# A change to a kernel

A Trainium2 kernel in raw Bass. Each change is traced through the code before it is run; then its result is given, and at the end why.

## The inputs

From the reference program:

~~~python
kernel_name = 'mk_xattn_ffn_d4_seqx_r8_2a48ef'
~~~

The reference program's inputs, by name, type and shape:

~~~text
x: float32 [4, 512, 128]
ctx_1024: float32 [4, 77, 128]
mask_Bx1xSxS2_bk1: bool [4, 1, 512, 77]
mask_BxS2_ik0: int32 [4, 77]
mask_1x1xSxS2_bk0: bool [1, 1, 512, 77]
L0_xattn_Wq: float32 [128, 128]
L0_xattn_bq: float32 [128]
L0_xattn_Wk: float32 [128, 128]
L0_xattn_bk: float32 [128]
L0_xattn_Wv: float32 [128, 128]
L0_xattn_bv: float32 [128]
L0_xattn_Wo: float32 [128, 128]
L0_xattn_bo: float32 [128]
L0_ffn_ln_gamma: float32 [128]
L0_ffn_ln_beta: float32 [128]
L0_ffn_gate_w: float32 [8, 128]
L0_ffn_w1: float32 [8, 256, 128]
L0_ffn_w2: float32 [8, 128, 256]
L1_xattn_q_w: float32 [128, 128]
L1_xattn_q_b: float32 [128]
L1_xattn_k_w: float32 [128, 128]
L1_xattn_k_b: float32 [128]
L1_xattn_v_w: float32 [128, 128]
L1_xattn_v_b: float32 [128]
L1_ffn_Wg: float32 [8, 128, 512]
L1_ffn_Wu: float32 [8, 128, 512]
L1_ffn_Wd: float32 [8, 512, 128]
L2_xattn_Wq: float32 [128, 128]
L2_xattn_Wk: float32 [128, 128]
L2_xattn_Wv: float32 [128, 128]
L2_xattn_Wo: float32 [128, 128]
L2_ffn_w1_shared: float32 [128, 512]
L2_ffn_w2_shared: float32 [512, 128]
L2_ffn_w1_routed: float32 [8, 128, 512]
L2_ffn_w2_routed: float32 [8, 512, 128]
L2_ffn_w_router: float32 [128, 8]
L3_xattn_gamma_media: float32 [128]
L3_xattn_beta_media: float32 [128]
L3_xattn_gamma_lat: float32 [128]
L3_xattn_beta_lat: float32 [128]
L3_xattn_Wq: float32 [128, 1024]
L3_xattn_bq: float32 [1024]
L3_xattn_Wkv: float32 [128, 2048]
L3_xattn_bkv: float32 [2048]
L3_xattn_Wo: float32 [1024, 128]
L3_xattn_bo: float32 [128]
L3_ffn_gate_w: float32 [128, 8]
L3_ffn_w1: float32 [8, 128, 512]
L3_ffn_w3: float32 [8, 128, 512]
L3_ffn_w2: float32 [8, 512, 128]
~~~

## The kernel

This version passes the check below. Parts that the changes do not touch are left out, as marked.

~~~python
import concourse.bass as bass
from concourse import mybir
from contextlib import ExitStack
PHASES = 8
B, S, D = 4, 512, 128
KC = 77
P = 128
NT = B * S // P
TB = 4
NB = NT // TB
EPS = 1e-5
NE = 8
H, HD = 16, 8
HG = 4
NG = H // HG
GW = HG * KC
NCH = 3
CH = -(-GW // NCH)
GWP = NCH * CH
VC = HD + 1
NEG = -1e30
LH, LD = 8, 128
KEYS = S + KC
KP = KC + 1
KW = S + KP
# ... lines 26 to 32 stand in the diff
          f0, f1, f2, f3, xw, xcols, out):
    f32, f32r, bf16 = mybir.dt.float32, mybir.dt.float32r, mybir.dt.bfloat16
    i32, u8 = mybir.dt.int32, mybir.dt.uint8
    ALU = mybir.AluOpType
    ACT = mybir.ActivationFunctionType
    AX = mybir.AxisListType
    ds = bass.ds
    stack = ExitStack()
    with stack:
        def sb(name, shape, dt=f32):
            return stack.enter_context(nc.sbuf_tensor(name, shape, dt))
        def sem(name):
            return stack.enter_context(nc.semaphore(name))
        psum = stack.enter_context(nc.psum_tensor("psum", [P, 8 * 512], f32))
        def bank(n, width=512):
            return psum[:, n * 512:n * 512 + width]
        x = sb("x", [P, NT, D])
        xh = sb("xh", [P, NB * KW], f32r)
        xl = sb("xl", [P, NB * KW], f32r)
# ... lines 52 to 58 stand in the diff
        nhv = sb("nhv", [P, NT])
        seed = sb("seed", [P, NT], i32)
        rstd = sb("rstd", [P, NT])
        rtmp = sb("rtmp", [P, NT])
        rstd2 = sb("rstd2", [P, NT])
        ctxT = sb("ctxT", [P, B * KC])
        aw = sb("aw", [P, 11 * P])
        wqh = sb("wqh", [P, 3 * P], f32r)
# ... lines 67 to 89 stand in the diff
        m1f = shared[:, 1024:1024 + B * KC].rearrange("p (b k) -> p b k", k=KC)
        m2u = shared[:, 1536:1536 + TB * KC // 4].bitcast(u8).rearrange("p (t k) -> p t k", k=KC)
        shifted = [shared[:, s * NG * GW:(s + 1) * NG * GW].rearrange("p (g k) -> p g k", g=NG)
# ... lines 93 to 109 stand in the diff
        combs = [shared[:, s * NT * P:(s + 1) * NT * P] for s in range(3)]
        gw = sb("gw", [P, 3, NE])
# ... lines 112 to 130 left out
        xwT = shared[:, 4096:4096 + 3 * 512]
        crow = wraw[0:KC, 2048:2048 + B * D].rearrange("k (b d) -> k b d", b=B)
# ... lines 133 to 140 stand in the diff
        xprob = [shared[:, s * KW:s * KW + KEYS] for s in range(XS)]
        wsum = sb("wsum", [P, NT])
        comb = sb("comb", [P, NT, NE])
        combT = shared[0:NE, 0:NT * P]
        one_rows = sb("one_rows", [NT, P])
        comb_dram = [nc.dram_tensor(f"comb_dram{n}", [NE + 1, NT * P], f32, kind="Internal").ap() for n in range(3)]
        x_loaded, ctx_loaded, small_loaded = sem("x_loaded"), sem("ctx_loaded"), sem("small_loaded")
# ... lines 148 to 151 left out
        xn_ready, xT_ps, xh_done, xl_done = sem("xn_ready"), sem("xT_ps"), sem("xh_done"), sem("xl_done")
        x_done = sem("x_done")
        k_ps, k_free, kh_done, kl_done = sem("k_ps"), sem("k_free"), sem("kh_done"), sem("kl_done")
# ... lines 155 to 161 stand in the diff
        o_used, ont_ready, ot_done, out_ready, x_upd = (
            sem("o_used"), sem("ont_ready"), sem("ot_done"), sem("out_ready"), sem("x_upd"))
# ... lines 164 to 178 left out
        stats_done = sem("stats_done")
# ... lines 180 to 183 left out
            def link(self, ins):
                self.n += 1
                ins.then_inc(self.sem, 1)
                self.eng.wait_ge(self.sem, self.base + self.n)
            def enter(self, i, each):
                self.outer, self.each = self.base + self.n, each
                self.base, self.n = i * each + self.outer, 0
            def leave(self, times):
                assert self.n == self.each, (self.n, self.each)
                self.base, self.n = self.outer + times * self.each, 0
# ... lines 194 to 250 left out
        split_before = {item: sum(it[0] != "y" for it in in_order[:j]) for j, item in enumerate(in_order)}
        def score_tile(n):
            return 4 * (n // 5) + n % 5 if n < SLOTS and n % 5 < 4 else None
        def key_cols(b, t):
# ... lines 255 to 260 stand in the diff
            return ap.broadcast_to([n if d == at else size for d, size in enumerate(ap.shape)])
        @block.sync
        def _(sp):
            sp.dma_start(ctxT[:], ctx_t).then_inc(ctx_loaded, 16)
# ... lines 265 to 271 stand in the diff
            sp.dma_start(x[:], x_in.rearrange("b (t p) d -> p (b t) d", p=P)).then_inc(x_loaded, 16)
            sp.dma_start(gw[:], gates.rearrange("p (n e) -> p n e", n=3)).then_inc(late_loaded, 16)
            sp.dma_start(xc[:], xcols).then_inc(late_loaded, 16)
            sp.dma_start(crow, ctx_rows.rearrange("b k d -> k b d")).then_inc(late_loaded, 16)
# ... lines 276 to 282 stand in the diff
                if routed:
                    sp.wait_ge(consts, 1)
                    sp.dma_start(comb_dram[f.route][NE, :].rearrange("(a n) -> a n", n=P), one_rows[:]
                                 ).then_inc(comb_stored, 16)
                if f.index > 1:
                    sp.wait_ge(x_done, weights_free(f))
                else:
                    sp.wait_ge(cols_ps, 1)
                with sp.Fori(0, f.iters) as i:
                    for s in range(f.U):
                        sp.wait_ge(f.split, i * f.U + (s + 1))
# ... lines 294 to 298 left out
                    for s in range(f.U if routed else 0):
                        sp.wait_ge(f.y_used, i * f.NS + (s + 1) * NB)
                        sp.dma_start(combs[s],
                                     comb_dram[f.route][ds(i * f.U + s, 1), :].broadcast_to([P, NT * P])).then_inc(f.cb_in[s], 16)
            sp.wait_ge(x_done, len(phases))
            sp.dma_start(out.rearrange("b (t p) d -> p (b t) d", p=P), x[:]).then_inc(out_stored, 16)
            sp.wait_ge(out_stored, 16)
        @block.gpsimd
        def _(pool):
            st = Steps(pool, pool_step)
            g = nc.gpsimd
            g.memset(ident[:], 0.0)
# ... lines 311 to 330 stand in the diff
            st.link(g.affine_select(out=spread, in_=spread, compare_op=ALU.not_equal, fill=1.0, base=0,
                                    pattern=[[0, HG], [-1, KC]], channel_multiplier=1))
            for j in range(NCH):
                g.affine_select(out=cmask[:, j], in_=cmask[:, j], compare_op=ALU.is_ge, fill=0.0,
                                base=KC - 1 - CH * j, pattern=[[0, NG], [KC, HG]], channel_multiplier=-1)
            st.link(g.affine_select(out=tri[:], in_=tri[:], compare_op=ALU.is_ge, fill=0.0, base=-1,
                                    pattern=[[1, NE], [-1, NE]], channel_multiplier=0))
# ... lines 338 to 341 left out
            def clear_yacc(n):
                pool.wait_ge(xT_ps, NB * (n + 1))
                pool.sem_inc(pool_turn, 1)
                g.memset(yacc, 0.0).then_inc(yacc_zero, 1)
# ... lines 346 to 362 stand in the diff
                        pool.wait_ge(x_rec, m + 1)
                        g.tensor_scalar(xprob[m % XS], xprob[m % XS], xrd[:, z], 1.0, ALU.mult, ALU.mult
                                        ).then_inc(x_norm, 1)
                else:
                    for s in range(f.U):
                        pool.sem_inc(f.split, 1)
# ... lines 369 to 384 left out
        def _(act):
# ... lines 386 to 407 left out
            for n, (kind, f) in enumerate(phases):
# ... lines 409 to 418 left out
                if kind == "wide":
# ... lines 420 to 434 left out
                    def softmax(m):
                        u = m // 4
                        act.wait_ge(xs_max, m + 1)
                        if u >= 2:
                            act.wait_ge(xt_ready, 5 * (u - 1))
                        z = slice(m % XS, m % XS + 1)
                        o = 2 * (m % 2) * 512 + 512 - K0
                        a.activation(xprob[m % XS], psum[:, o:o + KEYS], ACT.Exp,
                                     bias=xnm[:, z], accum_out=xsum[:, z]).then_inc(x_exp, 1)
# ... lines 444 to 450 left out
                    def result(b):
# ... lines 452 to 454 left out
                        a.activation(act_out[b % 2][:], bank(7), ACT.Identity, bias=ycol[:]).then_inc(xo_done, 1)
                    for item in first_items:
                        high(item)
                    for n in range(SLOTS + ATTEND + 2):
# ... lines 459 to 462 left out
                        for item in slot_items[n]:
                            high(item)
                        if n >= ATTEND and (n - ATTEND) % (5 * LH) == 5 * LH - 1:
# ... lines 466 to 499 stand in the diff
                        a.activation(lexp[:], lsub[:], ACT.Exp).then_inc(lexp_ready, 1)
                        for b in range(NB):
# ... lines 502 to 508 left out
                    if f.gated:
                        act.sem_inc(f.g_used, 2)
                    with act.Fori(0, f.iters) as i:
# ... lines 512 to 519 left out
                        def high(k):
                            if f.gated:
                                act.wait_ge(f.hf_done, i * f.NK + (k + 3))
                            else:
                                act.wait_ge(f.g_used, i * f.NK + (k + 1))
                            act.wait_ge(f.h_used, i * f.NK + (f.NK + k - 3))
                            a.activation(hh[k % 4], h_bank(f, k), ACT.Copy).then_inc(f.hh_done, 1)
# ... lines 527 to 532 left out
        def _(dve):
# ... lines 534 to 538 left out
            for l, c in enumerate((0, 2, None)):
# ... lines 540 to 549 left out
                v.tensor_tensor(vall[:, l, :].rearrange("k (b d) -> k b d", b=B),
                                bank(1)[0:KC, :].rearrange("k (b d) -> k b d", b=B),
                                bcast(prows[0:KC, l, :], B, 1), ALU.add).then_inc(v_done, 1)
                dve.wait_ge(kh_done, l + 1)
                v.tensor_tensor(kl[:, l, :], kf, kh[:, l, :].bitcast(f32), ALU.subtract).then_inc(kl_done, 1)
            dve.wait_ge(wq_hi, 1)
            for l, c in enumerate((0, 4, 7)):
                ins = v.tensor_tensor(wql[:, l * P:(l + 1) * P], aw[:, c * P:(c + 1) * P],
# ... lines 558 to 571 stand in the diff
            dve.wait_ge(late_loaded, 48)
            st.link(v.tensor_scalar(gwg[:], gw[:, 0, :], pcols[:, 4:5], None, ALU.mult))
# ... lines 574 to 578 left out
            v.tensor_scalar(betaB[:], betaB[:], pcols[:, 5:6], None, ALU.mult).then_inc(gate_done, 1)
# ... lines 580 to 624 left out
            for n, (kind, f) in enumerate(phases):
# ... lines 626 to 663 left out
                    if b + 2 < NB:
                        normalise(b + 2)
# ... lines 666 to 672 stand in the diff
                            hi, lw = ((ah, al), (bh, bl))[j]
                            v.scalar_tensor_tensor(lw[:, c], bank(4 + 2 * r + j), 1.0 if j else LD ** -0.5,
# ... lines 675 to 749 stand in the diff
                        what, k, t = item
                        if what == "y":
                            dve.wait_ge(yT_ps, NB * FF[7] + k + 1)
                            xb = x[:, k * TB:(k + 1) * TB, :]
# ... lines 754 to 756 left out
                            dve.sem_inc(pj_lo, 1)
                            block_stats(k, NB * FF[7] + k + 1)
                            return
                        dve.wait_ge(pj_hi, split_before[item] + 1)
# ... lines 761 to 831 left out
                        def low(k):
                            if f.gated:
                                dve.wait_ge(f.g_used, i * f.NK + (k + 3))
                                dve.wait_ge(f.u_ready, i * f.NK + (k + 1))
                                v.tensor_tensor(h_bank(f, k), act_out[k % 2][:], h_bank(f, k), ALU.mult
                                                ).then_inc(f.hf_done, 1)
# ... lines 838 to 869 left out
        def _(pe):
            mm = nc.tensor.matmul
            def mm3(dst, lh, ll, rh, rl, start=True, stop=True):
                mm(dst, ll, rh, start=start, stop=False)
                mm(dst, lh, rl, start=False, stop=False)
                return mm(dst, lh, rh, start=False, stop=stop)
# ... lines 876 to 929 left out
            for n, (kind, f) in enumerate(phases):
                for b in range(NB):
                    pe.wait_ge(xn_ready, NB * n + b + 1)
                    for t in range(TB):
                        ins = nc.tensor.transpose(bank(b)[:, t * P:(t + 1) * P], xn[:, b * TB + t, :], ident[:])
                    ins.then_inc(xT_ps, 1)
# ... lines 936 to 1027 stand in the diff
                    def project(item):
                        what, k, t = item
                        j = place[item]
# ... lines 1031 to 1049 left out
                    def scores(m):
                        u, qt = m // 4, m % 4
                        b = u // LH
                        if qt == 0:
                            pe.wait_ge(pj_lo, place[("q", u, 0)] + 1)
                        if m >= 2:
                            pe.wait_ge(x_exp, m - 1)
                        q = slice(qt * P, (qt + 1) * P)
                        o = 2 * (m % 2)
                        for dst, c in ((bank(o)[:, 512 - K0:512], slice(b * KW, b * KW + K0)),
                                       (bank(o + 1, KW - K0), slice(b * KW + K0, (b + 1) * KW))):
                            ins = mm3(dst, wqx[u % 3][:, q], wqxl[u % 3][:, q], xh[:, c], xl[:, c])
                        ins.then_inc(xs_ready, 1)
                    def turn(k):
                        u, j = k // 5, k % 5
                        if j == 0:
                            pe.wait_ge(x_norm, 4 * u + 4)
                        if k >= 2:
                            pe.wait_ge(xt_lo, k - 1)
                        r = key_rows(j)
                        for qt in range(4):
                            ins = nc.tensor.transpose(
                                bank(5 + k % 2)[r, qt * P:(qt + 1) * P],
                                xprob[(4 * u + qt) % XS][:, j * P:j * P + r.stop], ident[:])
                        ins.then_inc(xt_ready, 1)
# ... lines 1075 to 1214 left out
~~~

## The check

Each version is built for the chip and then run in the instruction-level simulator with its race detector on. The run must end, and the outputs must be finite and agree with the reference within bounds. A version can fail by a data race, a semaphore race, a deadlock, NaN or inf, wrong values, a read of memory that it has not written, or a refusal by the build. The simulator fills memory that was never written with NaN and refuses most reads of bytes that still belong to an earlier tile.

## Change 1, to the kernel above

~~~diff
--- before.py
+++ after.py
@@ -26,7 +26,7 @@
 K0 = 296
 NU = LH * NB
 XS = 8
-CREDIT = 4096
+KS = 96
 class Experts:
     pass
 def build(nc, x_in, ctx_t, ctx_rows, mask0, mask1, mask2, attn_w, cols, rows, gates,
@@ -52,7 +52,6 @@
         xn = sb("xn", [P, NT, D])
         ident = sb("ident", [P, P])
         identb = sb("identb", [P, P], bf16)
-        ones_row = sb("ones_row", [1, P])
         stats = sb("stats", [P, NT, 6])
         mv = sb("mv", [P, NT, 2])
         vpe = sb("vpe", [P, NT])
@@ -67,23 +66,21 @@
         wql = sb("wql", [P, 3 * P], f32r)
         pcols = sb("pcols", [P, 8])
         prows = sb("prows", [P, 3, D])
-        worow = sb("worow", [1, D])
-        kh = sb("kh", [P, 3, B * KC], f32r)
-        kl = sb("kl", [P, 3, B * KC], f32r)
+        bo = sb("bo", [P, D])
+        k3 = sb("k3", [P, 3 * NG * B * KC], f32r)
         vall = sb("vall", [KC, 3, B * D])
-        hmask = sb("hmask", [P, H])
+        hm32 = sb("hm32", [KS, HG])
         cmask = sb("cmask", [CH, NCH, NG, HG])
         spreadp = sb("spreadp", [KC, GWP])
         spread = spreadp[:, 0:GW].rearrange("k (h c) -> k h c", h=HG)
         kb = sb("kb", [P, 10 * S], f32r)
-        kbh = [kb[:, s * H * KC:(s + 1) * H * KC] for s in range(2)]
-        kbl = [kb[:, (2 + s) * H * KC:(3 + s) * H * KC] for s in range(2)]
+        kst = kb[0:KS, 0:B * NG * GW].rearrange("r (b g h k) -> r b g h k", b=B, g=NG, h=HG)
         vx = [sb(f"vx{s}", [CH, NCH, H, VC]) for s in range(2)]
-        qh = [sb(f"qh{s}", [P, S], f32r) for s in range(2)]
-        ql = [sb(f"ql{s}", [P, S], f32r) for s in range(2)]
-        maskneg = sb("maskneg", [P, 3, NT, KC], bf16)
+        qh = sb("qh", [P, S], f32r)
+        ql = sb("ql", [P, S], f32r)
+        maskneg = sb("maskneg", [P, NT + 2 * TB, KC], bf16)
         seen = sb("seen", [P, B])
-        smax = sb("smax", [P, 2, HG])
+        smax = sb("smax", [P, 2, 2 * HG])
         shared = sb("shared", [P, 3 * NT * P])
         m0u = shared[:, 0:NT * KC // 4].bitcast(u8).rearrange("p (t k) -> p t k", k=KC)
         m1i = shared[:, 512:512 + B * KC].bitcast(i32).rearrange("p (b k) -> p b k", k=KC)
@@ -93,17 +90,18 @@
                    for s in range(2)]
         probs = [shared[:, 2 * NG * GW + s * NG * GWP:2 * NG * GW + (s + 1) * NG * GWP]
                  .rearrange("p (g k) -> p g k", g=NG) for s in range(2)]
-        pT = [sb(f"pT{s}", [CH, NCH * P]) for s in range(2)]
+        act_out = [sb(f"act_out{s}", [P, 512]) for s in range(2)]
+        pT = [sb(f"pT{s}", [CH, NCH * P])[:, :] for s in range(2)] + [act_out[s][0:CH, 0:NCH * P] for s in range(2)]
         rden = sb("rden", [P, H])
         onorm = [sb(f"onorm{s}", [P, H, HD]) for s in range(2)]
         wraw = sb("wraw", [P, 3072])
         kf = wraw[:, 2560:2560 + B * KC]
         wh = sb("wh", [P, 3072], f32r)
         wl = sb("wl", [P, 3072], f32r)
-        act_out = [sb(f"act_out{s}", [P, 512]) for s in range(2)]
-        qf = act_out[0][:, :]
-        oT = sb("oT", [P, P])[:, :]
+        oT = [act_out[s][:, 384:512] for s in range(2)]
+        kh, kl = wh[:, 0:3 * B * KC].rearrange("p (l k) -> p l k", l=3), wl[:, 0:3 * B * KC].rearrange("p (l k) -> p l k", l=3)
         hhl = sb("hhl", [P, 8 * 512], f32r)
+        qst = [hhl[0:KS, s * NG * S:(s + 1) * NG * S].rearrange("r (g q) -> r g q", g=NG) for s in range(2)]
         hh = [hhl[:, s * 512:(s + 1) * 512] for s in range(4)]
         hl = [hhl[:, (4 + s) * 512:(5 + s) * 512] for s in range(4)]
         yacc = xn[:, :, :].rearrange("p t d -> p (t d)")
@@ -133,8 +131,8 @@
         med = sb("med", [P, B * KC])
         xg = [shared[:, XS * KW + s * 512:XS * KW + (s + 1) * 512] for s in range(2)]
         vo = [[wh[:, 0:5 * 512], wl[:, 0:5 * 512]], [kb[:, 0:5 * 512], kb[:, 5 * 512:10 * 512]]]
-        wqx = [qh[0][:], qh[1][:], kh[:, :, :].rearrange("p l k -> p (l k)")[:, 0:S]]
-        wqxl = [ql[0][:], ql[1][:], kl[:, :, :].rearrange("p l k -> p (l k)")[:, 0:S]]
+        wqx = [qh[:, :], k3[:, 0:S], k3[:, S:2 * S]]
+        wqxl = [ql[:, :], k3[:, 2 * S:3 * S], k3[:, 3 * S:4 * S]]
         xsum = sb("xsum", [P, XS])
         xnm = sb("xnm", [P, XS])
         xrd = sb("xrd", [P, XS])
@@ -155,7 +153,8 @@
         v_ps, v_done = sem("v_ps"), sem("v_done")
         wq_hi, wq_lo = sem("wq_hi"), sem("wq_lo")
         mask_done = sem("mask_done")
-        q_ps, q_evac, qh_done, q_ready = sem("q_ps"), sem("q_evac"), sem("qh_done"), sem("q_ready")
+        q_ps, qh_done, q_ready, qst_in = sem("q_ps"), sem("qh_done"), sem("q_ready"), sem("qst_in")
+        k3_in, bo_added = sem("k3_in"), sem("bo_added")
         vx_ps, vx_ready, kb_ready = sem("vx_ps"), sem("vx_ready"), sem("kb_ready")
         s_ready, s_used, p_ready = sem("s_ready"), sem("s_used"), sem("p_ready")
         pt_ready, pt_done, pv_done = sem("pt_ready"), sem("pt_done"), sem("pv_done")
@@ -255,6 +254,18 @@
             return slice(b * KW + t * P, b * KW + (t + 1) * P) if t < 4 else slice(b * KW + S, b * KW + S + KC)
         def key_rows(t):
             return slice(0, P if t < 4 else KC)
+        NSTEP = 2 * NT
+        DRAIN = 10
+        def prep_after(n):
+            return n // 8 + 1 if n % 8 == 1 and n // 8 + 1 < B else None
+        ring = {("q", 0): 0}
+        for n in range(NSTEP):
+            ring[("s", n)] = len(ring)
+            if prep_after(n) is not None:
+                ring[("q", prep_after(n))] = len(ring)
+        in_ring = {r: item for item, r in ring.items()}
+        def mask_of(l, t):
+            return t if l == 0 else NT + t // TB if l == 1 else NT + TB + t % TB
         block = stack.enter_context(nc.Block())
         def bcast(ap, n, at):
             ap = ap.unsqueeze(at)
@@ -265,7 +276,7 @@
             sp.dma_start(aw[:], attn_w).then_inc(ctx_loaded, 16)
             sp.dma_start(pcols[:], cols).then_inc(small_loaded, 16)
             sp.dma_start(prows[:, 0:2, :], bcast(rows[0:2, :], P, 0)).then_inc(small_loaded, 16)
-            sp.dma_start(worow[:], rows[2:3, :]).then_inc(small_loaded, 16)
+            sp.dma_start(bo[:], rows[2:3, :].broadcast_to([P, D])).then_inc(small_loaded, 16)
             sp.dma_start(m0u, mask0.rearrange("b o (t p) k -> p (b o t) k", p=P)).then_inc(mask_loaded, 16)
             sp.dma_start(m1i, bcast(mask1, P, 0)).then_inc(mask_loaded, 16)
             sp.dma_start(m2u, mask2.rearrange("b o (t p) k -> p (b o t) k", p=P)).then_inc(mask_loaded, 16)
@@ -276,7 +287,25 @@
             for r in range(2):
                 sp.dma_start(xwraw[r].rearrange("p (e n) -> p e n", e=4),
                              xw[r * 4:(r + 1) * 4, :, :].rearrange("e p n -> p e n")).then_inc(xw_in[r], 16)
+            for l in range(3):
+                sp.wait_ge(kl_done, l + 1)
+                for j, src in enumerate((kh, kh, kl)):
+                    for g in range(NG):
+                        c = (l * NG + g) * B * KC
+                        sp.dma_start(k3[32 * j:32 * (j + 1), c:c + B * KC].bitcast(f32),
+                                     src[32 * g:32 * (g + 1), l, :].bitcast(f32)).then_inc(k3_in, 16)
+            def stack_queries(l):
+                for b in range(B):
+                    sp.wait_ge(q_ready, B * l + b + 1)
+                    if b >= 2:
+                        sp.wait_ge(s_ready, NSTEP * l + 8 * (b - 1))
+                    for j, src in enumerate((qh, ql, qh)):
+                        for g in range(NG):
+                            sp.dma_start(qst[b % 2][32 * j:32 * (j + 1), g, :].bitcast(f32),
+                                         src[32 * g:32 * (g + 1), :].bitcast(f32)).then_inc(qst_in, 16)
             for kind, f in phases:
+                if kind == "attn":
+                    stack_queries(f)
                 if kind != "ffn":
                     continue
                 routed = f.route is not None
@@ -311,20 +340,22 @@
             g.memset(identb[:], 0.0)
             for w in (xh, xl):
                 g.memset(w[:, NT * P:].bitcast(f32), 0.0)
-            g.memset(ones_row[:], 1.0)
             g.memset(one_rows[:], 1.0)
-            g.memset(hmask[:], 1.0)
+            g.memset(hm32[:], 1.0)
             g.memset(cmask[:], 1.0)
             g.memset(spreadp[:], 0.0)
             g.memset(prows[:, 2, :], 0.0)
             st.link(g.memset(tri[:], 1.0))
             for m in (ident, identb):
-                g.affine_select(out=m[:], in_=m[:], compare_op=ALU.not_equal, fill=1.0, base=0,
-                                pattern=[[-1, P]], channel_multiplier=1)
-            st.link(g.affine_select(out=hmask[:], in_=hmask[:], compare_op=ALU.is_ge, fill=0.0, base=0,
-                                    pattern=[[-HD, H]], channel_multiplier=1))
-            g.affine_select(out=hmask[:], in_=hmask[:], compare_op=ALU.is_ge, fill=0.0, base=HD - 1,
-                            pattern=[[HD, H]], channel_multiplier=-1)
+                ins = g.affine_select(out=m[:], in_=m[:], compare_op=ALU.not_equal, fill=1.0, base=0,
+                                      pattern=[[-1, P]], channel_multiplier=1)
+            st.link(ins)
+            for j in range(3):
+                hm = hm32[32 * j:32 * (j + 1), :]
+                st.link(g.affine_select(out=hm, in_=hm, compare_op=ALU.is_ge, fill=0.0, base=0,
+                                        pattern=[[-HD, HG]], channel_multiplier=1))
+                st.link(g.affine_select(out=hm, in_=hm, compare_op=ALU.is_ge, fill=0.0, base=HD - 1,
+                                        pattern=[[HD, HG]], channel_multiplier=-1))
             for j in range(NCH):
                 g.affine_select(out=cmask[:, j], in_=cmask[:, j], compare_op=ALU.is_ge, fill=0.0,
                                 base=CH * j, pattern=[[0, NG], [-KC, HG]], channel_multiplier=1)
@@ -346,17 +377,19 @@
             for n, (kind, f) in enumerate(phases):
                 if kind == "attn":
                     l = f
-                    pool.wait_ge(kl_done, l + 1)
-                    with pool.Fori(0, 2) as i:
-                        for s in range(2):
-                            it = i + 2 * l
-                            pool.wait_ge(s_ready, it * 32 + (CREDIT + 16 * (s + 1) - 32))
-                            for src, dst in ((kh, kbh), (kl, kbl)):
-                                ins = g.tensor_tensor(
-                                    out=dst[s].rearrange("p (h k) -> p h k", h=H),
-                                    in0=bcast(src[:, l, ds(i * 2 * KC + s * KC, KC)].bitcast(f32), H, 1),
-                                    in1=bcast(hmask[:], KC, 2), op=ALU.mult)
-                            ins.then_inc(kb_ready, 1)
+                    pool.wait_ge(k3_in, 16 * 12 * (l + 1))
+                    if l:
+                        pool.wait_ge(s_ready, NSTEP * l)
+                    for b in range(B):
+                        k = k3[0:KS, l * NG * B * KC:(l + 1) * NG * B * KC].bitcast(f32).rearrange(
+                            "r (g b k) -> r g b k", g=NG, b=B)[:, :, b, :]
+                        g.tensor_tensor(out=kst[:, b], in0=bcast(k, HG, 2), in1=bcast(bcast(hm32[:], NG, 1), KC, 3),
+                                        op=ALU.mult).then_inc(kb_ready, 1)
+                    if l == 0:
+                        for b in range(B):
+                            pool.wait_ge(xn_ready, b + 1)
+                            xb = x[:, b * TB:(b + 1) * TB, :]
+                            g.tensor_tensor(out=xb, in0=xb, in1=bcast(bo[:], TB, 1), op=ALU.add).then_inc(bo_added, 1)
                 elif kind == "wide":
                     for m in range(4 * NU):
                         z = slice(m % XS, m % XS + 1)
@@ -466,34 +499,43 @@
                             result((n - ATTEND) // (5 * LH))
                 if kind == "attn":
                     l, lo = f, (0 if f == 0 else 1)
-                    with act.Fori(0, 2) as i:
-                        it, io = i + 2 * l, i + 2 * lo
-                        def prep(s):
-                            act.wait_ge(q_evac, it * 2 + (s + 1))
-                            a.activation(qh[s][:], qf, ACT.Copy).then_inc(qh_done, 1)
-                        def copy_pT(n):
-                            act.wait_ge(pt_ready, it * 32 + (n + 1))
-                            if n >= 2:
-                                act.wait_ge(pv_done, it * 32 + (n - 1))
-                            a.activation(pT[n % 2][:], bank(2 + n % 2, NCH * P)[0:CH, :], ACT.Copy
-                                         ).then_inc(pt_done, 1)
-                        def copy_oT(t):
-                            act.wait_ge(ont_ready, io * 8 + (t + 1))
-                            a.activation(oT, bank(6)[:, 0:P], ACT.Copy).then_inc(ot_done, 1)
-                        prep(0)
-                        for t in range(8 + 2):
-                            if t == 2:
-                                prep(1)
-                            for gr in range(NG):
-                                if 1 <= t < 9:
-                                    copy_pT(4 * (t - 1) + gr)
-                                if gr == 1 and t >= 2 and l != 1:
-                                    copy_oT(t - 2)
-                            if t < 8:
-                                act.wait_ge(s_used, it * 32 + (CREDIT + 4 * t + 4))
-                                a.activation(probs[t % 2][:, :, 0:GW], shifted[t % 2][:], ACT.Exp
-                                             ).then_inc(p_ready, 1)
-                        act.wait_ge(x_upd, it * 8 + 8)
+                    def high(b):
+                        act.wait_ge(q_ps, B * l + b + 1)
+                        if b or l:
+                            act.wait_ge(qst_in, 16 * 12 * (B * l + b))
+                        o = 2 * (ring[("q", b)] % 2)
+                        if l < 2:
+                            ins = a.activation(qh[:], bank(o), ACT.Identity, bias=pcols[:, 2 * l:2 * l + 1])
+                        else:
+                            ins = a.activation(qh[:], bank(o), ACT.Copy)
+                        ins.then_inc(qh_done, 1)
+                    def softmax(n):
+                        act.wait_ge(s_used, NSTEP * l + n + 1)
+                        if n >= 4:
+                            act.wait_ge(pt_ready, 2 * (NSTEP * l + n - 3))
+                        t, g = n // 2, slice(2 * (n % 2), 2 * (n % 2) + 2)
+                        a.activation(probs[t % 2][:, g, 0:GW], shifted[t % 2][:, g, :], ACT.Exp).then_inc(p_ready, 1)
+                    def copy_pT(k):
+                        act.wait_ge(pt_ready, 2 * NSTEP * l + k + 1)
+                        if k >= 4:
+                            act.wait_ge(pv_done, 2 * NSTEP * l + k - 3)
+                        a.activation(pT[k % 4], bank(4 + k % 2, NCH * P)[0:CH, :], ACT.Copy).then_inc(pt_done, 1)
+                    def copy_oT(t):
+                        act.wait_ge(ont_ready, NT * lo + t + 1)
+                        if t >= 2:
+                            act.wait_ge(out_ready, NT * lo + t - 1)
+                        a.activation(oT[t % 2], bank(7)[:, t % 2 * 256:t % 2 * 256 + P], ACT.Copy).then_inc(ot_done, 1)
+                    high(0)
+                    for n in range(NSTEP + DRAIN):
+                        if 1 <= n <= NSTEP:
+                            softmax(n - 1)
+                        if 0 <= n - 2 < NSTEP:
+                            copy_pT(2 * (n - 2))
+                            copy_pT(2 * (n - 2) + 1)
+                        if n % 2 and 0 <= (n - 5) // 2 < NT and l != 1:
+                            copy_oT((n - 5) // 2)
+                        if n < NSTEP and prep_after(n) is not None:
+                            high(prep_after(n))
                 if kind == "ffn":
                     if f.route is not None:
                         act.wait_ge(lsub_ready, f.route + 1)
@@ -558,14 +600,11 @@
                                       wqh[:, l * P:(l + 1) * P].bitcast(f32), ALU.subtract)
             ins.then_inc(wq_lo, 1)
             dve.wait_ge(mask_loaded, 48)
-            v.tensor_scalar(maskneg[:, 0], m0u, NEG, None, ALU.mult)
+            v.tensor_scalar(maskneg[:, 0:NT], m0u, NEG, None, ALU.mult)
             st.link(v.tensor_scalar(m1f, m1i, 0.0, None, ALU.is_gt))
             v.tensor_reduce(seen[:], m1f, AX.X, ALU.min)
-            for b in range(B):
-                v.tensor_scalar(maskneg[:, 1, b * TB:(b + 1) * TB], bcast(m1f[:, b], TB, 1), NEG, None, ALU.mult)
-            for b in range(B):
-                ins = v.tensor_scalar(maskneg[:, 2, b * TB:(b + 1) * TB], m2u, -NEG, NEG, ALU.mult, ALU.add)
-            st.link(ins)
+            v.tensor_scalar(maskneg[:, NT:NT + TB], m1f, NEG, None, ALU.mult)
+            st.link(v.tensor_scalar(maskneg[:, NT + TB:NT + 2 * TB], m2u, -NEG, NEG, ALU.mult, ALU.add))
             st.link(v.tensor_scalar(seen[:], seen[:], -1.0, 1.0, ALU.mult, ALU.add))
             st.link(v.reciprocal(rden[:, 0:B], seen[:]))
             v.tensor_tensor(seen[:], seen[:], rden[:, 0:B], ALU.mult).then_inc(mask_done, 1)
@@ -666,7 +705,6 @@
                 if kind == "attn":
                     l, lo = f, (0 if f == 0 else 1)
                     if l == 0:
-                        dve.sem_inc(s_used, CREDIT)
                         dve.wait_ge(ab_hi, 4)
                         for r, j in ((1, 1), (0, 0), (0, 1), (1, 0)):
                             c = slice(r * 512, (r + 1) * 512)
@@ -675,75 +713,71 @@
                                                    hi[:, c].bitcast(f32), ALU.mult, ALU.subtract).then_inc(ab_lo, 1)
                     for s in range(2):
                         st.link(v.memset(probs[s][:, :, GW:GWP], 0.0))
-                    per = 8 * (4 + 1) + (8 if l == 1 else 0)
-                    with dve.Fori(0, 2) as i:
-                        st.enter(i, per)
-                        it, io = i + 2 * l, i + 2 * lo
-                        def prep(s):
-                            dve.wait_ge(q_ps, it * 2 + (s + 1))
-                            if s:
-                                dve.wait_ge(q_ready, it * 2 + s)
-                            if l < 2:
-                                ins = v.tensor_scalar(qf, bank(7), pcols[:, 2 * l:2 * l + 1], None, ALU.add)
-                            else:
-                                ins = v.tensor_copy(qf, bank(7))
-                            ins.then_inc(q_evac, 1)
-                            dve.wait_ge(qh_done, it * 2 + (s + 1))
-                            v.tensor_tensor(ql[s][:], qf, qh[s][:].bitcast(f32), ALU.subtract).then_inc(q_ready, 1)
-                            dve.wait_ge(vx_ps, it * 2 + (s + 1))
-                            v.tensor_tensor(
-                                vx[s][:, :, :, 0:HD].rearrange("r j h d -> r (j h) d"),
-                                bank(7)[0:CH, 0:NCH * D].rearrange("r (n d) -> r n d", d=HD),
-                                bcast(cmask[:].rearrange("r j g h -> r (j g h)"), HD, 2),
-                                ALU.mult).then_inc(vx_ready, 1)
-                        def shift(n):
-                            dve.wait_ge(s_ready, it * 32 + (CREDIT + n + 1))
-                            s3 = bank(n % 2, GW).rearrange("p (h k) -> p h k", h=HG)
-                            st.link(v.tensor_reduce(smax[:, n % 2, :], s3, AX.X, ALU.max))
-                            v.tensor_tensor(shifted[(n // 4) % 2][:, n % 4, :].rearrange("p (h k) -> p h k", h=HG),
-                                            s3, bcast(smax[:, n % 2, :], KC, 2), ALU.subtract).then_inc(s_used, 1)
-                        def norm(t):
-                            dve.wait_ge(pv_done, it * 32 + (4 * t + 4))
-                            o3 = bank(4 + t % 2, H * VC).rearrange("p (h c) -> p h c", h=H)
-                            st.link(v.reciprocal(rden[:], o3[:, :, HD:VC].rearrange("p h c -> p (h c)")))
-                            if l == 1:
-                                st.link(v.tensor_scalar(rden[:], rden[:], seen[:, ds(2 * i + (t // 4), 1)], None, ALU.mult))
-                            if t >= 2 and l != 1:
-                                dve.wait_ge(ont_ready, io * 8 + (t - 1))
-                            ins = v.tensor_tensor(onorm[t % 2][:], o3[:, :, 0:HD], bcast(rden[:], HD, 2), ALU.mult)
-                            ins.then_inc(o_used, 1)
-                            if l == 1:
-                                dve.wait_ge(o_used, it * 8 + (t + 1))
-                                xt = x[:, ds(i * 8 + t, 1), :]
-                                v.tensor_tensor(xt, xt, onorm[t % 2][:].rearrange("p h d -> p (h d)").unsqueeze(1),
-                                                ALU.add).then_inc(x_upd, 1)
-                        def tile_stats(t):
-                            dve.wait_ge(x_upd, it * 8 + (t + 1))
-                            v.bn_stats(stats[:, ds(i * 8 + t, 1), :].rearrange("p t c -> p (t c)"),
-                                       x[:, ds(i * 8 + t, 1), :].rearrange("p t c -> p (t c)")).then_inc(stats_done, 1)
-                        def update(t):
-                            dve.wait_ge(out_ready, io * 8 + (t + 1))
-                            xt = x[:, ds(i * 8 + t, 1), :]
-                            v.tensor_tensor(xt, xt, bank(6)[:, P:2 * P].unsqueeze(1), ALU.add).then_inc(x_upd, 1)
-                        prep(0)
-                        for t in range(8 + (2 if l != 1 else 1)):
-                            if t == 2:
-                                prep(1)
-                            if t < 8:
-                                if t >= 2:
-                                    dve.wait_ge(p_ready, it * 8 + (t - 1))
-                                for gr in range(NG):
-                                    shift(4 * t + gr)
-                            if l == 1 and 2 <= t:
-                                tile_stats(t - 2)
-                            if 1 <= t < 9:
-                                norm(t - 1)
-                            if t >= 3 and l != 1:
-                                tile_stats(t - 3)
-                            if t >= 2 and l != 1:
-                                update(t - 2)
-                        tile_stats(7)
-                    st.leave(2)
+                    def low(b):
+                        o = 2 * (ring[("q", b)] % 2)
+                        dve.wait_ge(qh_done, B * l + b + 1)
+                        if l < 2:
+                            ins = v.scalar_tensor_tensor(ql[:], bank(o), pcols[:, 2 * l:2 * l + 1],
+                                                         qh[:].bitcast(f32), ALU.add, ALU.subtract)
+                        else:
+                            ins = v.tensor_tensor(ql[:], bank(o), qh[:].bitcast(f32), ALU.subtract)
+                        ins.then_inc(q_ready, 1)
+                        dve.wait_ge(vx_ps, B * l + b + 1)
+                        if b >= 2:
+                            dve.wait_ge(pv_done, 2 * NSTEP * l + 16 * (b - 1))
+                        v.tensor_tensor(
+                            vx[b % 2][:, :, :, 0:HD].rearrange("r j h d -> r (j h) d"),
+                            bank(o + 1)[0:CH, 0:NCH * D].rearrange("r (n d) -> r n d", d=HD),
+                            bcast(cmask[:].rearrange("r j g h -> r (j g h)"), HD, 2),
+                            ALU.mult).then_inc(vx_ready, 1)
+                    def shift(n):
+                        t, g = n // 2, slice(2 * (n % 2), 2 * (n % 2) + 2)
+                        o = 2 * (ring[("s", n)] % 2)
+                        dve.wait_ge(s_ready, NSTEP * l + n + 1)
+                        s4 = psum[:, o * 512:(o + 2) * 512].rearrange("p (g k) -> p g k", g=2)[:, :, 0:GW].rearrange(
+                            "p g (h k) -> p g h k", h=HG)
+                        top = smax[:, n % 2, :].rearrange("p (g h) -> p g h", g=2)
+                        st.link(v.tensor_reduce(top, s4, AX.X, ALU.max))
+                        if n >= 4:
+                            dve.wait_ge(p_ready, NSTEP * l + n - 3)
+                        v.tensor_tensor(shifted[t % 2][:, g, :].rearrange("p g (h k) -> p g h k", h=HG),
+                                        s4, bcast(top, KC, 3), ALU.subtract).then_inc(s_used, 1)
+                    def norm(t):
+                        dve.wait_ge(pv_done, 2 * NSTEP * l + 4 * t + 4)
+                        o3 = bank(6)[:, t % 2 * 256:t % 2 * 256 + H * VC].rearrange("p (h c) -> p h c", h=H)
+                        st.link(v.reciprocal(rden[:], o3[:, :, HD:VC].rearrange("p h c -> p (h c)")))
+                        if l == 1:
+                            st.link(v.tensor_scalar(rden[:], rden[:], seen[:, t // TB:t // TB + 1], None, ALU.mult))
+                        if t >= 2 and l != 1:
+                            dve.wait_ge(ont_ready, NT * lo + t - 1)
+                        v.tensor_tensor(onorm[t % 2][:], o3[:, :, 0:HD], bcast(rden[:], HD, 2), ALU.mult
+                                        ).then_inc(o_used, 1)
+                    def update(t):
+                        if l == 0 and t % TB == 0:
+                            dve.wait_ge(bo_added, t // TB + 1)
+                        if l == 1:
+                            dve.wait_ge(o_used, NT * l + t + 1)
+                            y = onorm[t % 2][:].rearrange("p h d -> p (h d)")
+                        else:
+                            dve.wait_ge(out_ready, NT * lo + t + 1)
+                            y = bank(7)[:, t % 2 * 256 + P:t % 2 * 256 + 2 * P]
+                        v.tensor_tensor(x[:, t, :], x[:, t, :], y, ALU.add).then_inc(x_upd, 1)
+                    def tile_stats(t):
+                        dve.wait_ge(x_upd, NT * l + t + 1)
+                        v.bn_stats(stats[:, t, :], x[:, t, :]).then_inc(stats_done, 1)
+                    behind = 5 if l == 1 else 7
+                    low(0)
+                    for n in range(NSTEP + DRAIN):
+                        if n % 2 and 0 <= (n - 5) // 2 < NT:
+                            norm((n - 5) // 2)
+                        if n < NSTEP:
+                            shift(n)
+                            if prep_after(n) is not None:
+                                low(prep_after(n))
+                        if n % 2 and 0 <= (n - behind) // 2 < NT:
+                            update((n - behind) // 2)
+                        if n % 2 and 0 <= (n - behind - 2) // 2 < NT:
+                            tile_stats((n - behind - 2) // 2)
                     dve.sem_inc(x_done, 1)
                 elif kind == "wide":
                     def low(item):
@@ -936,92 +970,92 @@
                 if kind == "attn":
                     l, lo = f, (0 if f == 0 else 1)
                     if l == 0:
-                        pe.sem_inc(s_ready, CREDIT)
                         pe.wait_ge(ab_lo, 4)
                         pe.wait_ge(wq_lo, 1)
                         pe.wait_ge(mask_done, 1)
                     pe.wait_ge(xl_done, NB * (n + 1))
-                    with pe.Fori(0, 2) as i:
-                        it, io = i + 2 * l, i + 2 * lo
-                        def prep(s):
-                            if s:
-                                pe.wait_ge(vx_ready, it * 2 + s)
-                            cur = ds(i * 1024 + s * 512, 512)
-                            w = slice(l * P, (l + 1) * P)
-                            mm3(bank(7), wqh[:, w], wql[:, w], xh[:, cur], xl[:, cur]).then_inc(q_ps, 1)
-                            pe.wait_ge(q_evac, it * 2 + (s + 1))
-                            for j in range(NCH):
-                                ins = mm(bank(7)[0:CH, j * D:(j + 1) * D], spreadp[:, j * CH:(j + 1) * CH],
-                                         vall[:, l, ds(i * 2 * D + s * D, D)], start=True, stop=True)
-                            ins.then_inc(vx_ps, 1)
-                        def scores(n):
-                            t, gr = n // 4, n % 4
-                            s, tq = t // 4, t % 4
-                            if tq == 0 and gr == 0:
-                                pe.wait_ge(q_ready, it * 2 + (s + 1))
-                                pe.wait_ge(kb_ready, it * 2 + (s + 1))
-                            pe.wait_ge(s_used, it * 32 + (CREDIT + n - 1))
-                            q = slice(tq * P, (tq + 1) * P)
-                            w = slice(gr * GW, (gr + 1) * GW)
-                            dst = bank(n % 2, GW)
-                            mm3(dst, qh[s][:, q], ql[s][:, q], kbh[s][:, w], kbl[s][:, w], stop=False)
-                            mm(dst.rearrange("p (h k) -> p h k", h=HG), identb[:],
-                               maskneg[:, l, ds(i * 8 + t, 1), :].broadcast_to([P, HG, KC]),
-                               start=False, stop=True).then_inc(s_ready, 1)
-                        def transp(n):
-                            t, gr = n // 4, n % 4
-                            if gr == 0:
-                                pe.wait_ge(p_ready, it * 8 + (t + 1))
-                            if n >= 2:
-                                pe.wait_ge(pt_done, it * 32 + (n - 1))
-                            for j in range(NCH):
-                                ins = nc.tensor.transpose(bank(2 + n % 2)[0:CH, j * P:(j + 1) * P],
-                                                          probs[t % 2][:, gr, j * CH:(j + 1) * CH], ident[:])
-                            ins.then_inc(pt_ready, 1)
-                        def values(n):
-                            t, gr = n // 4, n % 4
-                            if t % 4 == 0 and gr == 0:
-                                pe.wait_ge(vx_ready, it * 2 + (t // 4 + 1))
-                            if gr == 0 and t >= 2:
-                                pe.wait_ge(o_used, it * 8 + (t - 1))
-                            pe.wait_ge(pt_done, it * 32 + (n + 1))
-                            for j in range(NCH):
-                                ins = mm(bank(4 + t % 2)[:, gr * HG * VC:(gr + 1) * HG * VC],
-                                         pT[n % 2][:, j * P:(j + 1) * P],
-                                         vx[t // 4][:, j, gr * HG:(gr + 1) * HG, :].rearrange("r h c -> r (h c)"),
-                                         start=(j == 0), stop=(j == NCH - 1))
-                            ins.then_inc(pv_done, 1)
-                        def turn(t):
-                            pe.wait_ge(o_used, it * 8 + (t + 1))
-                            if t >= 1:
-                                pe.wait_ge(x_upd, it * 8 + t)
-                            nc.tensor.transpose(bank(6)[:, 0:P], onorm[t % 2][:].rearrange("p h d -> p (h d)"),
-                                                ident[:]).then_inc(ont_ready, 1)
-                        def project(t):
-                            pe.wait_ge(ot_done, io * 8 + (t + 1))
-                            wo = aw[:, (3 if l == 0 else 10) * P:(4 if l == 0 else 11) * P]
-                            ins = mm(bank(6)[:, P:2 * P], oT, wo, start=True, stop=(l != 0))
-                            if l == 0:
-                                ins = mm(bank(6)[:, P:2 * P], ones_row[:], worow[:], start=False, stop=True)
-                            ins.then_inc(out_ready, 1)
-                        prep(0)
-                        for t in range(8 + 2):
-                            if t == 2:
-                                prep(1)
-                            for gr in range(NG):
-                                if t < 8:
-                                    scores(4 * t + gr)
-                                if 1 <= t < 9:
-                                    transp(4 * (t - 1) + gr)
-                                    if gr:
-                                        values(4 * (t - 1) + gr - 1)
-                                if gr == 1 and t >= 2 and l != 1:
-                                    turn(t - 2)
-                            if 1 <= t < 9:
-                                values(4 * (t - 1) + 3)
-                            if t >= 2 and l != 1:
-                                project(t - 2)
-                        pe.wait_ge(x_upd, it * 8 + 8)
+                    def ring_bank(item):
+                        r = ring[item]
+                        if r >= 2:
+                            what, k = in_ring[r - 2]
+                            if what == "s":
+                                pe.wait_ge(s_used, NSTEP * l + k + 1)
+                            else:
+                                pe.wait_ge(vx_ready, B * l + k + 1)
+                        return 2 * (r % 2)
+                    def prep(b):
+                        o = ring_bank(("q", b))
+                        w, c = slice(l * P, (l + 1) * P), slice(b * S, (b + 1) * S)
+                        mm3(bank(o), wqh[:, w], wql[:, w], xh[:, c], xl[:, c]).then_inc(q_ps, 1)
+                        for j in range(NCH):
+                            ins = mm(bank(o + 1)[0:CH, j * D:(j + 1) * D], spreadp[:, j * CH:(j + 1) * CH],
+                                     vall[:, l, b * D:(b + 1) * D], start=True, stop=True)
+                        ins.then_inc(vx_ps, 1)
+                    def scores(n):
+                        t, b = n // 2, n // 8
+                        o = ring_bank(("s", n))
+                        if n % 8 == 0:
+                            pe.wait_ge(qst_in, 16 * 12 * (B * l + b + 1))
+                            pe.wait_ge(kb_ready, B * l + b + 1)
+                        for j in range(2):
+                            g = 2 * (n % 2) + j
+                            dst = bank(o + j, GW)
+                            mm(dst, qst[b % 2][:, g, t % TB * P:(t % TB + 1) * P],
+                               kst[:, b, g].rearrange("r h k -> r (h k)"), start=True, stop=False)
+                            ins = mm(dst.rearrange("p (h k) -> p h k", h=HG), identb[:],
+                                     bcast(maskneg[:, mask_of(l, t), :], HG, 1), start=False, stop=True)
+                        ins.then_inc(s_ready, 1)
+                    def turn(k):
+                        n, t, g = k // 2, k // 4, k % 4
+                        if k % 2 == 0:
+                            pe.wait_ge(p_ready, NSTEP * l + n + 1)
+                        if k >= 2:
+                            pe.wait_ge(pt_done, 2 * NSTEP * l + k - 1)
+                        for j in range(NCH):
+                            ins = nc.tensor.transpose(bank(4 + k % 2)[0:CH, j * P:(j + 1) * P],
+                                                      probs[t % 2][:, g, j * CH:(j + 1) * CH], ident[:])
+                        ins.then_inc(pt_ready, 1)
+                    def values(k):
+                        t, g, b = k // 4, k % 4, k // 16
+                        if k % 16 == 0:
+                            pe.wait_ge(vx_ready, B * l + b + 1)
+                        if g == 0 and t >= 2:
+                            pe.wait_ge(o_used, NT * l + t - 1)
+                        pe.wait_ge(pt_done, 2 * NSTEP * l + k + 1)
+                        o = t % 2 * 256 + g * HG * VC
+                        for j in range(NCH):
+                            ins = mm(bank(6)[:, o:o + HG * VC], pT[k % 4][:, j * P:(j + 1) * P],
+                                     vx[b % 2][:, j, g * HG:(g + 1) * HG, :].rearrange("r h c -> r (h c)"),
+                                     start=(j == 0), stop=(j == NCH - 1))
+                        ins.then_inc(pv_done, 1)
+                    def turn_out(t):
+                        pe.wait_ge(o_used, NT * l + t + 1)
+                        if t >= 2:
+                            pe.wait_ge(x_upd, NT * l + t - 1)
+                        nc.tensor.transpose(bank(7)[:, t % 2 * 256:t % 2 * 256 + P],
+                                            onorm[t % 2][:].rearrange("p h d -> p (h d)"), ident[:]).then_inc(ont_ready, 1)
+                    def project(t):
+                        pe.wait_ge(ot_done, NT * lo + t + 1)
+                        wo = aw[:, (3 if l == 0 else 10) * P:(4 if l == 0 else 11) * P]
+                        o = t % 2 * 256 + P
+                        mm(bank(7)[:, o:o + P], oT[t % 2], wo, start=True, stop=True).then_inc(out_ready, 1)
+                    prep(0)
+                    for n in range(NSTEP + DRAIN):
+                        if n < NSTEP:
+                            scores(n)
+                        if 0 <= n - 2 < NSTEP:
+                            turn(2 * (n - 2))
+                            turn(2 * (n - 2) + 1)
+                        if n % 2 and 0 <= (n - 5) // 2 < NT and l != 1:
+                            turn_out((n - 5) // 2)
+                        if 0 <= n - 3 < NSTEP:
+                            values(2 * (n - 3))
+                            values(2 * (n - 3) + 1)
+                        if n % 2 == 0 and 0 <= (n - 6) // 2 < NT and l != 1:
+                            project((n - 6) // 2)
+                        if n < NSTEP and prep_after(n) is not None:
+                            prep(prep_after(n))
+                    pe.wait_ge(x_upd, NT * (l + 1))
                 elif kind == "wide":
                     pe.wait_ge(xl_done, NB * (n + 1))
                     pe.wait_ge(med_lo, 1)
~~~

### Trace

1. The hunks in order.
- Constants: `CREDIT` goes, `KS = 96` comes.
- Buffers: `ones_row`, `worow`, `hmask`, the old `kh`/`kl`, the second `qh`/`ql` and the standalone `oT` go. `bo`, `k3` and `hm32` come. `kst` lies in `kb`, `qst` in `hhl`, `kh`/`kl` in `wh`/`wl`, and `pT[2..3]` and `oT` in `act_out`. `maskneg` shrinks and `smax` grows.
- Wide operands: `wqx`/`wqxl` move onto `qh`, `ql` and `k3`.
- Semaphores: `q_evac` goes; `qst_in`, `k3_in` and `bo_added` come.
- `ring`, `prep_after` and `mask_of` are added.
- SP: 36 DMAs fill `k3`, and `stack_queries` fills `qst`.
- Pool: `hm32`, `kst`, and bias `bo` added into `x`.
- ACT, DVE and PE: attention is unrolled. Banks 0-3 form a ring, 4-5 take transposes, 6 values, 7 output.
- The mask setup is compacted.

2. Space. Removed bytes per partition: 512 + 512 + 7392 (`kh`, `kl`) + 64 + 4096 (`qh`, `ql`) + 3696 (`maskneg`) + 512 (`oT`) = 16784. Added: 512 + 14784 (`k3`) + 16 + 32 = 15344. The total falls. `kst` needs 4·4·308 = 4928 of 5120 columns, and `qst` needs 2·4·512 = 4096 of 4096. `pT` takes columns 0-383 of `act_out` and `oT` takes 384-511. All fit.

3. Arithmetic of the stacked product. The query blocks are `(qh, ql, qh)` and the key blocks `(kh, kh, kl)`, giving qh·kh + ql·kh + qh·kl, the three terms of `mm3`. Group g holds partitions 32g..32g+31, four heads of eight. `hm32` keeps 8h ≤ p ≤ 8h+7 in each 32-row block. The mask index is t for l = 0, 16 + t//4 for l = 1 and 20 + t%4 for l = 2, matching the three `maskneg` writes. Values are right.

4. Ring. q0 is 0, s0 is 1, s1 is 2, q1 is 3, s2 is 4. PE issues `scores(1)` and then `prep(1)`, the same order. `scores(1)` at r = 2 waits `vx_ready` for q0, which follows `qh_done` and the `ql` subtraction. `prep(1)` at r = 3 waits `s_used` for s0. In the middle, q2 follows s9, and the last preparation, q3, follows s17. These banks are handed over whole.

5. Could `stack_queries` hang? At b = 2 it waits `s_ready` 8, given by scores 0..7, which need only batches 0 and 1. `high(1)` waits `qst_in` 192, given by batch 0's twelve DMAs, issued after `q_ready` 1. No cycle appears. That wait also keeps batch 1's DMAs behind all of batch 0's, so `qst_in` counts cleanly.

6. Does `k3_in` have such a gate? SP waits `kl_done, l + 1`, issues twelve DMAs and moves to the next l. Pool waits `k3_in, 16 * 12 * (l + 1)`, so 192 for l = 0. No printed line makes `kl_done` 2 depend on `k3_in`. With l = 1's DMAs in flight, their early increments can fill the 192 while an engine still lags on l = 0. The Trainium skill's DMA bandwidth page says exactly this of two in-flight DMAs sharing a semaphore. This is possible, depending on how far apart `kl_done` 1 and 2 fall. Also, the l = 1 and l = 2 reads of `wh`/`wl` have no full-count wait printed before the FFN split; the split lines are left out.

7. Bias. Pool adds `bo` into `x` after `xn_ready, b + 1`, and DVE's update waits `bo_added, t // TB + 1`. The load of `bo` reaches Pool through DVE's `kl_done`, if the omitted `small_loaded` wait counts all three DMAs; that line is not shown.

8. `pT` rotation. `copy_pT(k)` for k ≥ 4 waits `pv_done` k-3, releasing slot k%4. Transposes k ≥ 2 wait `pt_done` k-1, so banks 4 and 5 alternate with their reader finished. This part holds.

9. Bank 6. The old values bank was `bank(4 + t % 2)`, two banks. Now `values` writes `bank(6)[:, o:o + HG * VC]` with `o = t % 2 * 256 + g * HG * VC`, and `norm` reads `bank(6)[:, t % 2 * 256:...]`. Both tiles share one 2 KiB bank. `start=True` clears only bits, and finished data stays, so values survive that. What about simultaneous access? The only reuse wait is `if g == 0 and t >= 2: pe.wait_ge(o_used, NT * l + t - 1)`.

10. By hand, l = 0. PE does `values` 0,1 at n = 3, then 2,3 at n = 4. At n = 5 it does 4,5, tile 1, with no `o_used` wait since t = 1; it needs only `pt_done` 5 and 6. DVE at n = 5 does `norm(0)`, released by `pv_done` 4, and reads columns 0-143 of bank 6 for the reciprocal and the product. PE writes columns 256-327 of bank 6 on the same partitions. Nothing orders these two. Middle trip, t = 8: PE waits `o_used` 7, which is tile 6, while DVE may still read tile 7. At t = 15 PE waits for tile 13 while tile 14 is read. The pattern recurs throughout the phase.

11. The PSUM page of the Trainium skill says a TensorE write and a VectorE read in one bank and quadrant collide even at disjoint columns. Halves of 256 columns therefore give no protection.

12. Bank 7 has the same shape. `turn_out(t)` waits `x_upd` only for tile t-2, while ACT's `copy_oT` or DVE's `update` can read tile t-1 in the other half. The old code waited `x_upd, it * 8 + t`, clearing the whole bank first. That protection has gone, and ACT's `copy_oT(t)` can also meet DVE's `update(t-1)`.

13. Weighing. The unordered PE write against the DVE read in bank 6 is present on every schedule and recurs for each tile; bank 7 repeats it. The `k3_in` count is an earlier, timing-dependent semaphore fault and the main rival. No hang or wrong formula was found. The forecast is a data race of the PSUM bank kind, first at `values(4)` against `norm(0)`.

Verdict before the run: it fails with a data race (chance of passing: 27 in 100).

### Result

The version failed with a semaphore race.

~~~text
SemaphoreRace: Pool (I-500) waits for semaphore $128 k3_in >= 192, which can be met by SP (I-67) (incremented it to 16), SP (I-68) (incremented it to 32), SP (I-69) (incremented it to 48), SP (I-70) (incremented it to 64), SP (I-71) (incremented it to 80), SP (I-72) (incremented it to 96), SP (I-73) (incremented it to 112), SP (I-74) (incremented it to 128), SP (I-75) (incremented it to 144), SP (I-76) (incremented it to 160), SP (I-77) (incremented it to 176), SP (I-78) (incremented it to 192) and also by SP (I-71) (incremented it to 80), SP (I-72) (incremented it to 96), SP (I-73) (incremented it to 112), SP (I-74) (incremented it to 128), SP (I-75) (incremented it to 144), SP (I-76) (incremented it to 160), SP (I-77) (incremented it to 176), SP (I-78) (incremented it to 192), SP (I-80) (incremented it to 208), SP (I-81) (incremented it to 224), SP (I-82) (incremented it to 240), SP (I
~~~

## Trying a fix

Step 6 found it: Pool (I-500) is the l = 0 wait for 192; SP I-67 to I-78 are its twelve DMAs, and I-80 onward belongs to l = 1. The cut message names `k3_in`. SP must await each dozen, the last included, before moving on.

~~~diff
--- before.py
+++ after.py
@@ -295,4 +295,5 @@
                         sp.dma_start(k3[32 * j:32 * (j + 1), c:c + B * KC].bitcast(f32),
                                      src[32 * g:32 * (g + 1), l, :].bitcast(f32)).then_inc(k3_in, 16)
+                sp.wait_ge(k3_in, 16 * 12 * (l + 1))
             def stack_queries(l):
                 for b in range(B):
~~~

SP now waits for 192, 384 and 576, so each later increment follows the ones Pool counted. The last wait also puts the reads of `kh` and `kl` before SP's FFN loads. No new cycle shows: `k3_in` needs only issued DMAs. Space is unchanged. The shared halves of banks 6 and 7 may still be refused if the detector works by bank, and the left-out lines remain a risk. Chance of passing: 66 in 100.

The patched version failed with a data race.

~~~text
PsumBankConflict: PSUM bank conflict (core 0): DVE READ(psum) and the earlier PE WRITE(psum) both use PSUM bank 7, partitions 0-31, and nothing orders them: the earlier instruction is PE instruction #194 and engine DVE is only synchronized with PE instructions through #187. Two engines may not access one 2048-byte PSUM bank within the same 32-partition quadrant at the same time, reads included and whether or not their bytes overlap (here partitions 0-127 on PE and 0-127 on DVE): the bank is one single-ported RAM per partition and the hardware does not arbitrate. On trn2 the NEFF runs to completion and NRT reports TRAINIUM_NC_ERROR_TYPE_PSUM_COLLISION (NRT_EXEC_COMPLETED_WITH_ERR, code 1004), a colliding read can return corrupted data and a colliding Activation or DVE write is mostly dropped; measured for every pairing of a PE write, an Activation read or write and a DVE read or write in one block, clean across quadrants and across banks. Order the two with a semaphore wait, or put them on different banks. (neuron-cc's scheduler fences such pairs, in a pass concourse does not run; Til
~~~

### A second try, on top of the first

The `k3_in` fault is gone; one that it hid, named in step 12, shows. PE #187 matches the last of `scores(7)`, which DVE awaited in `shift(7)`. Six transposes of `turn` follow, so #194 is `turn_out(1)`, meeting `update(0)` on bank 7. The change's `x_upd` wait releases only tile t - 2; it must cover t - 1. Moved alone, that hangs: at n = 9 `turn_out(2)` would await `update(1)`, behind `low(2)`, which needs the later `prep(2)`. So `low` must follow `update`. Bank 6 has the slip for l = 1: elsewhere `turn_out(t)` awaits `norm(t)` before the values of tile t + 1, but l = 1 skips it. The message is cut after this pair.

~~~diff
--- before.py
+++ after.py
@@ -774,8 +774,8 @@
                         if n < NSTEP:
                             shift(n)
-                            if prep_after(n) is not None:
-                                low(prep_after(n))
                         if n % 2 and 0 <= (n - behind) // 2 < NT:
                             update((n - behind) // 2)
+                        if n < NSTEP and prep_after(n) is not None:
+                            low(prep_after(n))
                         if n % 2 and 0 <= (n - behind - 2) // 2 < NT:
                             tile_stats((n - behind - 2) // 2)
@@ -1021,6 +1021,6 @@
                         if k % 16 == 0:
                             pe.wait_ge(vx_ready, B * l + b + 1)
-                        if g == 0 and t >= 2:
-                            pe.wait_ge(o_used, NT * l + t - 1)
+                        if g == 0 and t >= 1:
+                            pe.wait_ge(o_used, NT * l + t)
                         pe.wait_ge(pt_done, 2 * NSTEP * l + k + 1)
                         o = t % 2 * 256 + g * HG * VC
@@ -1032,6 +1032,6 @@
                     def turn_out(t):
                         pe.wait_ge(o_used, NT * l + t + 1)
-                        if t >= 2:
-                            pe.wait_ge(x_upd, NT * l + t - 1)
+                        if t >= 1:
+                            pe.wait_ge(x_upd, NT * l + t)
                         nc.tensor.transpose(bank(7)[:, t % 2 * 256:t % 2 * 256 + P],
                                             onorm[t % 2][:].rearrange("p h d -> p (h d)"), ident[:]).then_inc(ont_ready, 1)
~~~

Bank 7 now goes from transpose to copy, product and update before the next tile; bank 6 goes to the next tile only after `norm`. The main new risk is a hang. At n = 9, `update(1)` needs only `project(1)` from n = 8, and `low(2)` still gets `values(15)` at n = 10 without waiting for itself. Counts use the same bases. A further fault behind left-out lines remains possible. Chance of passing: 77 in 100.

The patched version passed the check.

The pass confirms the three waits and the moved `low` together; the bank 6 hunk was not run alone, and nothing was run on a chip. The faults are cured: each wait orders the accesses or increments themselves. Some overlap is given up: SP holds each layer's `k3` loads until the previous twelve have landed, `turn_out(t)` no longer runs beside `update(t - 1)`, and at l = 1 the `values` of tile t + 1 no longer run beside `norm(t)`.

## Why change 1 failed

The deciding rule for `k3_in`: an increment that a wait did not count is safe if it is ordered after that wait, or after the increments that the wait counted. The next layer's increments were ordered after neither. Before the change there was no such count: Pool read `kh` and `kl` directly after `kl_done`. By the DMA bandwidth page that step 6 names, a chip could be harmed too: Pool could build `kst` from `k3` rows that have not landed. How often is not run.

The rule for the second fault: two engines on one PSUM bank and quadrant need an order, disjoint columns or not. Before the change, `values` alternated two banks and `turn(t)` waited for the update of tile t - 1. By the Trainium skill's PSUM page, where two such accesses meet, a chip raises an error and the read mostly returns wrong data.

The trace in hindsight. Step 13 went wrong in its ranking. Step 6 had derived the first fault with its numbers, yet step 13 put it below the bank fault as "timing-dependent". The race detector asks which sets of increments could meet a wait, not how likely they are. Order also spoke for it: Pool's wait at l = 0 comes before `kb_ready`, which `scores(0)` needs, so it precedes every `values` and `norm`.

Steps 9 and 10 missed an order in bank 6. For l = 0 and l = 2, `turn_out(t)` stands before `values` of tile t + 1 in PE's loop and waits `o_used` for tile t. So `values(4)` could not meet `norm(0)` at l = 0, and "Nothing orders these two" is false there. Only l = 1, which skips `turn_out`, lacked the order. The same wait refutes step 10's trips at t = 8 and t = 15, and step 13's "present on every schedule" with its forecast of `values(4)` against `norm(0)`.

Step 12 named the right bank, which the second run bore out, but was wrong about one reader. `project(t-1)` precedes `turn_out(t)` and waits `ot_done` for `copy_oT(t-1)`, so ACT has finished with tile t-1. DVE's `update(t-1)` is the reader left unordered, against `turn_out(t)`, `copy_oT(t)` and `project(t)`.

Step 6's remark on the later reads of `wh` and `wl` was left open by the failing version. In the patched version SP waits for all 36 loads before it goes on.

To carry over. When a loop issues batches of DMAs on one semaphore and a consumer waits for a cumulative count, check that the next batch's increments are ordered after that wait or after the increments that it counted. If nothing orders that, treat the wait as a semaphore race at its first use, and rank it before faults further downstream. Before calling two accesses to a PSUM bank unordered, follow every wait that stands earlier in the same engine's loop, phase by phase.
